# A change to a kernel

A Trainium2 kernel in Tile. Each change is traced through the code before it is run; then its result is given, and at the end why.

## The inputs

From the reference program:

~~~python
kernel_name = 'mk_macaron_d2_jaxref_r4_c1d1af'
~~~

The reference program's inputs, by name, type and shape:

~~~text
L0_attn_x: float32 [8, 1024, 256]
L0_attn_Wqkv_w: float32 [768, 256]
L0_attn_Wqkv_b: float32 [768]
L0_attn_out_w: float32 [256, 256]
L0_attn_out_b: float32 [256]
L0_attn_gamma_raw: float32 [16]
L0_ffn_w_gate: float32 [704, 256]
L0_ffn_w_up: float32 [704, 256]
L0_ffn_w_down: float32 [256, 704]
L1_attn_w_q: float32 [256, 256]
L1_attn_w_k: float32 [256, 256]
L1_attn_w_v: float32 [256, 256]
L1_attn_w_o: float32 [256, 256]
L1_attn_gate: float32 [16]
L1_attn_memories: float32 [4, 16, 16, 16]
L1_attn_memory_norms: float32 [4, 16, 16]
L1_ffn_W1: float32 [1024, 256]
L1_ffn_b1: float32 [1024]
L1_ffn_W2: float32 [256, 1024]
L1_ffn_b2: float32 [256]
~~~

## The kernel

This version passes the check below. Parts that the changes do not touch are left out, as marked.

~~~python
from contextlib import ExitStack
from types import SimpleNamespace
import concourse.bass as bass
import concourse.tile as tile
from concourse import mybir
from concourse.masks import make_identity
from concourse._compat import with_exitstack
F32 = mybir.dt.float32
F32R = mybir.dt.float32r
I32 = mybir.dt.int32
AF = mybir.ActivationFunctionType
ALU = mybir.AluOpType
AX = mybir.AxisListType
PSUM = bass.MemoryType.PSUM
P = 128
D = 256
H = 16
HD = 16
HT = 8
G = 4
TG = G * P
# ... lines 22 to 24 left out
FP4_MAGIC = 2.0**22 - 64.0
FP4_LEAST = 1.25 * FP4_MAGIC
# ... lines 27 to 54 left out
):
    nc = tc.nc
    NB, S, _ = x.shape
    NG = NB * S // TG
    GB = S // TG
    CB = S // P
    NI = w_gate.shape[0]
# ... lines 62 to 66 left out
    NHALF = NI // 2
    NW = 2 * NI // P
    x_v = x.rearrange("b s d -> (b s) d").rearrange("(g t p) d -> g p t d", t=G, p=P)
    out_v = out.rearrange("b s d -> (b s) d").rearrange("(g t p) d -> g p t d", t=G, p=P)
    const = ctx.enter_context(tc.tile_pool(name="const", bufs=1))
    xpool = ctx.enter_context(tc.tile_pool(name="xpool", bufs=1))
    xn_pool = ctx.enter_context(tc.tile_pool(name="xn_pool", bufs=1))
    ln_pool = ctx.enter_context(tc.tile_pool(name="ln_pool", bufs=2))
# ... lines 75 to 85 left out
    quarters = [(w_gate, 0), (w_up, 0), (w_gate, NHALF), (w_up, NHALF)]
    def load_rows(eng, n0, n1):
        at, end = n0 * P, n1 * P
        while at < end:
            (w, row), off = quarters[at // NHALF], at % NHALF
            n = min(NHALF - off, end - at)
# ... lines 92 to 105 left out
    X = []
    for g in range(NG):
        xg = xpool.tile([P, G, D], F32, name=f"x_{g}")
        X.append(xg)
# ... lines 110 to 116 left out
    wd_n = raw.tile([P, 2, NI], F32, name="wd_n")
    for g in range(1, NG):
        nc.sync.dma_start(out=X[g], in_=x_v[g])
# ... lines 120 to 147 left out
    ones = const.tile([P, P], F32, name="ones")
    nc.gpsimd.memset(ones, 1.0)
    tri = const.tile([P, P], F32, name="tri")
    nc.gpsimd.affine_select(
        out=tri, in_=ones, pattern=[[1, P]], compare_op=ALU.is_ge, fill=0.0, base=0,
# ... lines 153 to 155 left out
    nc.gpsimd.affine_select(
        out=blk8, in_=ones[:, 0:HT], pattern=[[-HD, HT]], compare_op=ALU.is_ge, fill=0.0, base=0,
# ... lines 158 to 164 left out
    nc.vector.tensor_reduce(
        pm, blk8.rearrange("p (h e) -> p e h", e=2), AX.X, ALU.add
# ... lines 167 to 169 left out
        def pin(ins):
            e = ins.ins.engine
            if e in last:
                tc.add_manual_dep(
                    ins.ins, last[e].name,
                    mybir.DependencyInfo(
                        mybir.DependencyClass.NoSync, mybir.DependencyReason.DATA
                    ),
                    reason="order",
                )
            if not loose:
                last[e] = ins.ins
            return ins
# ... lines 183 to 189 left out
    pin, behind = order_keeper()
    def tile_stats(xt, mv):
        st = ln_pool.tile([P, 6], F32, tag="ln_s1", name="ln_s1")
        pin(nc.vector.bn_stats(out=st, in_=xt))
        pin(nc.vector.bn_aggr(out=mv, in_=st))
    def norm_terms(mv, r, b):
        n = mv.shape[1]
        va = ln_pool.tile([P, n], F32, tag="ln_va", name="ln_va", bufs=1)
        def seed():
            pin(nc.vector.tensor_scalar(va, mv[:, :, 1], LN_EPS, None, ALU.add))
# ... lines 200 to 204 left out
            pin(nc.vector.tensor_scalar(b, mv[:, :, 0], -1.0, None, ALU.mult))
# ... lines 206 to 211 left out
    def statistics(sizes, dues):
        mv = ln_pool.tile([P, NG * G, 2], F32, tag="ln_mv", name="ln_mv")
        lr = ln_pool.tile([P, NG * G], F32, tag="ln_r", name="ln_r")
        lb = ln_pool.tile([P, NG * G], F32, tag="ln_b", name="ln_b")
        def work(g0, size):
            out = []
            for n in range(G * g0, G * (g0 + size)):
                out.append(lambda n=n: tile_stats(X[n // G][:, n % G, :], mv[:, n, :]))
            n = slice(G * g0, G * (g0 + size))
            terms = []
            def term(k):
                if not terms:
                    terms.extend(norm_terms(mv[:, n, :], lr[:, n], lb[:, n]))
# ... lines 225 to 228 left out
        for size in sizes:
            size = min(size, NG - g0)
# ... lines 231 to 238 left out
            begun, g0 = due, g0 + size
        def advance(u):
            for share in plan.get(u, ()):
                share()
        def normalize(dst, g, only=None, pin=lambda ins: ins, apart=False):
            def centred(j):
                n = G * g + j
                pin(
                    nc.scalar.activation(
                        dst[:, j, :], X[g][:, j, :], AF.Identity, bias=lb[:, n : n + 1]
                    )
                )
            def scaled(j):
                n = G * g + j
                pin(
                    nc.scalar.activation(
                        dst[:, j, :], dst[:, j, :], AF.Copy, scale=lr[:, n : n + 1]
                    )
                )
            tiles = range(G) if only is None else (only,)
            if apart:
                for j in tiles:
                    centred(j)
            for j in tiles:
                if not apart:
                    centred(j)
                scaled(j)
        return SimpleNamespace(
            mv=mv, lr=lr, first=first, advance=advance, normalize=normalize
        )
# ... lines 269 to 275 stand in the diff
            (GB + 3, 3, 4, NG), [max(0, G * (g - GB) - 3) for g in range(NG)]
        ),
    }
    begun = {}
    def begin(kind, left):
        if kind not in begun:
            ln = statistics(*PLANS[kind])
            begun[kind] = [ln, list(ln.first)]
        ln, shares = begun[kind]
        for _ in range(-(-len(shares) // left)):
            shares.pop(0)()
        if left == 1:
            xn = xn_pool.tile([P, G, D], F32, tag="xn", name="xn")
            ln.normalize(xn, 0)
            begun[kind] = (ln, xn)
    def fp4_scale(v, pool, mul, pin):
        vb = v.rearrange("p (b k) -> p b k", k=16)
        np_, nb, _ = vb.shape
        am = pool.tile([P, nb], F32, tag="q_am", name="q_am")[:np_]
        pin(nc.vector.tensor_reduce(am, vb, AX.X, ALU.max, apply_absolute_value=True))
        sc = pool.tile([P, nb], F32, tag="q_sc", name="q_sc")[:np_]
        pin(nc.vector.tensor_scalar(sc, am, -1.0 / 6.0, -1e-12, ALU.mult, ALU.min))
        rs = pool.tile([P, nb], F32, tag="q_rs", name="q_rs")[:np_]
        pin(nc.vector.tensor_scalar(rs, sc, -FP4_TIE, None, ALU.mult))
        pin(nc.vector.reciprocal(rs, rs))
        pin(mul.tensor_tensor(vb, vb, rs[:, :, None].to_broadcast([np_, nb, 16]), ALU.mult))
        return sc
    def fp4_round(v, sc, pool, mul, pin):
        vb = v.rearrange("p (b k) -> p b k", k=16)
        np_, nb, _ = vb.shape
        mg = pool.tile([P, nb * 16], F32, tag="q_mg", name="q_mg")[:np_]
        nc.scalar.activation(mg, v, AF.Abs, scale=FP4_MAGIC)
        pin(nc.vector.scalar_tensor_tensor(v, mg, FP4_LEAST, v, ALU.max, ALU.add))
        pin(nc.vector.scalar_tensor_tensor(v, mg, FP4_LEAST, v, ALU.max, ALU.subtract))
        pin(mul.tensor_tensor(vb, vb, sc[:, :, None].to_broadcast([np_, nb, 16]), ALU.mult))
    def transpose_group(src, dst, psum, tag, both_act=False, pin=lambda ins: ins):
        for k in range(2):
            pt = psum.tile([P, TG], F32, tag=tag, name="pt")
            for j in range(G):
                pin(
                    nc.tensor.transpose(
                        pt[:, j * P : (j + 1) * P], src[:, j, k * P : (k + 1) * P], ident
                    )
                )
            if k == 0 or both_act:
                nc.scalar.copy(dst[:, k, :], pt)
            else:
                pin(nc.vector.tensor_copy(dst[:, k, :], pt))
    def fp4_first(xn, mg, pool):
        v = xn.rearrange("p t d -> p (t d)")
        vb = v.rearrange("p (b k) -> p b k", k=16)
        nb = G * D // 16
        wide = [P, nb, 16]
        am = pool.tile([P, nb], F32, tag="q0_am", name="q_am")
        pin(nc.vector.tensor_reduce(am, vb, AX.X, ALU.max, apply_absolute_value=True))
        sc = pool.tile([P, nb], F32, tag="q0_sc", name="q_sc")
        pin(nc.vector.tensor_scalar(sc, am, -1.0 / 6.0, -1e-12, ALU.mult, ALU.min))
        rs = pool.tile([P, nb], F32, tag="q0_rs", name="q_rs")
# ... lines 334 to 345 stand in the diff
    with (
        tc.tile_pool(name="prep_ps", bufs=2, space=PSUM, side="right") as prep_ps,
        tc.tile_pool(name="prep_pq", bufs=1, space=PSUM, side="right") as prep_pq,
        tc.tile_pool(name="prep_q", bufs=2, side="right") as prep_q,
    ):
        qp0 = prep_pq.tile([P, 2, 512], F32, name="qp0")
        mg0 = prep_pq.tile([P, 1024], F32, name="mg0")
        mg1 = prep_pq.tile([P, 1024], F32, name="mg1")
        A0.dec = w_a0.tile([P, 4, 4, P], F32, name="dec")
        A0.gq = w_a0.tile([P, 2, P], F32, name="gq")
        A0.gk = w_a0.tile([P, H], F32, name="gk")
        A0.gs = w_a0.tile([P, 2], F32, name="gs")
        ea = prep_q.tile([P, H + 2], F32, name="ea", bufs=1)
        def log_decays():
            pin(nc.scalar.activation(gsig, gsig, AF.Sigmoid))
            pin(nc.scalar.activation(ea, A0.lng, AF.Abs))
            pin(nc.scalar.activation(ea, ea, AF.Exp, scale=-1.0))
            pin(nc.scalar.activation(ea, ea, AF.Ln, bias=1.0))
        ii = prep_q.tile([P, P], I32, name="ii", bufs=1)
        df = prep_q.tile([P, P], F32, name="df", bufs=1)
        nc.gpsimd.iota(ii, pattern=[[1, P]], base=0, channel_multiplier=-1)
        nc.gpsimd.tensor_copy(df, ii)
        nc.gpsimd.tensor_scalar(df, df, 0.0, 1.0, ALU.max, ALU.mult)
        ii2 = prep_q.tile([P, P], I32, name="ii2", bufs=1)
        tf = prep_q.tile([P, P], F32, name="tf", bufs=1)
        nc.gpsimd.iota(ii2, pattern=[[1, P]], base=1, channel_multiplier=0)
        nc.gpsimd.tensor_copy(tf, ii2)
        ii3 = prep_q.tile([P, 1], I32, name="ii3", bufs=1)
        sf = prep_q.tile([P, 1], F32, name="sf", bufs=1)
        nc.gpsimd.iota(ii3, pattern=[[0, 1]], base=P - 1, channel_multiplier=-1)
        nc.gpsimd.tensor_copy(sf, ii3)
        def factors():
            pin(nc.vector.scalar_tensor_tensor(A0.lng, A0.lng, 0.0, ea, ALU.min, ALU.subtract))
            pin(nc.scalar.activation(A0.gk, A0.lng[:, 0:H], AF.Exp, scale=sf))
            pin(nc.scalar.activation(A0.gs, A0.lng[:, H : H + 2], AF.Exp, scale=float(P)))
            for m in range(2):
                pin(
                    nc.scalar.activation(
                        A0.gq[:, m, :], tf, AF.Exp, scale=A0.lng[:, H + m : H + m + 1]
                    )
                )
        def decays(heads):
            for h in heads:
                pin(
                    nc.scalar.activation(
                        A0.dec[:, h % HT // 2, h // HT * 2 + h % 2, :], df, AF.Exp,
                        scale=A0.lng[:, h : h + 1],
                    )
                )
        def scale_part(v, bank, at, cuts):
# ... lines 396 to 399 left out
            pin(nc.vector.tensor_reduce(am, vb, AX.X, ALU.max, apply_absolute_value=True))
# ... lines 401 to 404 left out
            sc = prep_q.tile([P, nb], F32, tag="q_sc", name="q_sc", bufs=3)
            pin(nc.scalar.copy(sc, sp))
            out = []
            for b0, b1 in zip(cuts, cuts[1:]):
# ... lines 409 to 414 left out
                def magnitude(mg, part=part):
                    nm = 16 * (part.stop - part.start)
                    pin(
                        nc.scalar.activation(
                            mg[:, :nm], v[:, 16 * part.start : 16 * part.stop], AF.Abs,
                            scale=FP4_MAGIC,
                        )
                    )
                def round_part(mg, part=part, wide=wide):
                    vp = v[:, 16 * part.start : 16 * part.stop]
                    mg = mg[:, : 16 * wide[1]]
                    for op in (ALU.add, ALU.subtract):
                        pin(nc.vector.scalar_tensor_tensor(vp, mg, FP4_LEAST, vp, ALU.max, op))
                    pin(
                        nc.gpsimd.tensor_tensor(
                            vb[:, part], vb[:, part], sc[:, part, None].to_broadcast(wide),
# ... lines 431 to 433 left out
                out.append((magnitude, round_part))
# ... lines 435 to 437 left out
        def weights_turn(n0, n1):
            pts = []
            for k in range(2):
# ... lines 441 to 448 left out
                pts.append(pt)
# ... lines 450 to 453 left out
        ln = statistics(*PLANS["start"])
# ... lines 455 to 459 left out
        for share in ln.first:
            share()
        xn = xn_pool.tile([P, G, D], F32, tag="xn", name="xn")
        ln.normalize(xn, 0, pin=pin, apart=True)
        round_a(mg0)
        copied_a = weights_turn(0, 3)
        round_b(mg1)
        factors()
        decays(range(0, 3))
        ((mag_x, round_x),) = scale_part(
            xn.rearrange("p t d -> p (t d)"), 0, 128, (0, G * D // 16)
        )
        decays(range(3, 8))
        mag_x(mg0)
        copied_a()
        copied_b = weights_turn(3, 6)
        (mag_c, round_c), (mag_d, round_d) = scale_part(rows(6, NW), 1, 128, (0, 48, 80))
        decays(range(8, 12))
        mag_c(mg1)
        copied_b()
        round_x(mg0)
        mag_d(mg0)
        decays(range(12, H))
        for k in range(2):
            pt = prep_ps.tile([P, TG], F32, tag="pt", name="pt")
            for j in range(G):
                pin(
                    nc.tensor.transpose(
                        pt[:, j * P : (j + 1) * P], xn[:, j, k * P : (k + 1) * P], ident
                    )
                )
            pin(nc.scalar.copy(xt_0[:, k, :], pt))
        round_c(mg1)
        copied_c = weights_turn(6, 9)
# ... lines 494 to 499 stand in the diff
        wd_sc[c] = fp4_scale(wd_n[:, c, :], raw, nc.gpsimd, pin)
    def prep_down(c):
        fp4_round(wd_n[:, c, :], wd_sc.pop(c), raw, nc.gpsimd, pin)
    def prep_down_turn(ps, tag):
        for i, (k0, kn) in enumerate(DCH):
            pt = ps.tile([P, D], F32, tag=tag, name="ptd")
            for c in range(2):
                pin(
                    nc.tensor.transpose(
                        pt[:kn, c * P : (c + 1) * P], wd_n[:, c, k0 : k0 + kn], ident
                    )
                )
            pin(nc.scalar.copy(wd[:kn, i, :], pt[:kn, :]))
    def load_a0():
        A0.wqkv = w_a0.tile([P, 2, 3 * D], F32, name="wqkv")
        A0.ow = w_a0.tile([P, 2, D], F32, name="ow")
        A0.bq = w_a0.tile([P, 2], F32, name="bq")
        A0.bk = w_a0.tile([P, 2], F32, name="bk")
        A0.bv = w_a0.tile([P, D], F32, name="bv")
        A0.ob = w_a0.tile([P, D], F32, name="ob")
        nc.sync.dma_start(out=A0.bv, in_=wqkv_b[2 * D : 3 * D].partition_broadcast(P))
        nc.sync.dma_start(out=A0.ob, in_=out_b.partition_broadcast(P))
        A0.bqp = w_a0.tile([P, 2, 2], F32, name="bqp")
        nc.sync.dma_start(out=A0.wqkv, in_=wqkv_t.rearrange("(k p) n -> p k n", p=P))
        nc.sync.dma_start(out=A0.ow, in_=out_w_t.rearrange("(k p) n -> p k n", p=P))
        nc.sync.dma_start(out=A0.bq, in_=wqkv_b[0:D].rearrange("(m p) -> p m", p=P))
        nc.sync.dma_start(out=A0.bk, in_=wqkv_b[D : 2 * D].rearrange("(m p) -> p m", p=P))
    def prep_decay(r):
        for me in range(4):
# ... lines 529 to 535 left out
    def prep_ternary(w, raw_w, prep, ps, tag):
# ... lines 537 to 540 left out
        def sums():
            pin(
                nc.vector.tensor_reduce(
                    ab, raw_w.rearrange("p k n -> p (k n)"), AX.X, ALU.add,
# ... lines 545 to 547 left out
        def total():
            pa = ps.tile([P, 1], F32, tag=tag, name="pa")
            pin(nc.tensor.matmul(pa, lhsT=ones, rhs=ab, start=True, stop=True))
            pin(nc.vector.tensor_scalar(rc, pa, 1.0 / (P * n), 1e-8, ALU.mult, ALU.max))
            pin(nc.vector.reciprocal(rc, rc))
        def rounded(q):
# ... lines 554 to 558 left out
            pin(
                nc.vector.scalar_tensor_tensor(
                    w[:, part, :].rearrange("p k n -> p (k n)"), wf, 0.5, lo,
                    ALU.is_gt, ALU.subtract,
# ... lines 563 to 576 left out
                    memb[:, c, :, e, :], mem_d[:, c], pm[:, e : e + 1], 1.0, ALU.mult, ALU.mult
                )
        nc.gpsimd.memset(nrmb, 0.0)
        nc.gpsimd.memset(dblk, 0.0)
        for c in range(2):
            nc.gpsimd.tensor_copy(dblk[:, c, c * HT : (c + 1) * HT], blk8)
            for m in range(NM):
                nc.gpsimd.tensor_scalar(
                    nrmb[:, c, :, c, m, :], blk8.rearrange("p (r e) -> p r e", e=2),
                    nrm_d[:, c, m : m + 1], 1.0, ALU.mult, ALU.mult,
                )
        nc.vector.tensor_scalar(gneg, gsig, -1.0, 1.0, ALU.mult, ALU.add)
        nc.vector.tensor_copy(
            gsr.rearrange("p r c e -> p c r e"),
            gsig.rearrange("p (c r e) -> p c r e", c=2, e=2),
        )
    def ffn_fp4(prepare, after):
        with ExitStack() as st:
            lnp = st.enter_context(tc.tile_pool(name="f0_ln", bufs=2))
            hp = st.enter_context(tc.tile_pool(name="f0_h", bufs=3))
            ps_t = st.enter_context(tc.tile_pool(name="f0_pt", bufs=2, space=PSUM))
            ps_h = st.enter_context(tc.tile_pool(name="f0_ph", bufs=2, space=PSUM))
            ps_o = st.enter_context(tc.tile_pool(name="f0_po", bufs=1, space=PSUM))
            ps_q = st.enter_context(tc.tile_pool(name="f0_pq", bufs=1, space=PSUM))
            xts, hs, hts = {}, {}, {}
            raw_w_stack, raw_w = ExitStack(), {}
            ln, xts[0] = begun.pop("fp4")
            qp = ps_q.tile([P, 1024], F32, name="qp")
            def norm(g, tiles):
                if 0 in tiles:
# ... lines 607 to 612 stand in the diff
            def scale(v, pool, at):
                vb = v.rearrange("p (b k) -> p b k", k=16)
                _, nb, _ = vb.shape
                am, sp = qp[:, at : at + nb], qp[:, at + nb : at + 2 * nb]
                pin(nc.vector.tensor_reduce(am, vb, AX.X, ALU.max, apply_absolute_value=True))
                pin(nc.vector.tensor_scalar(sp, am, -1.0 / 6.0, -1e-12, ALU.mult, ALU.min))
                rs = pool.tile([P, nb], F32, tag="q_rs", name="q_rs")
                pin(nc.vector.tensor_scalar(rs, sp, -FP4_TIE, None, ALU.mult))
                pin(nc.vector.reciprocal(rs, rs))
                sc = pool.tile([P, nb], F32, tag="q_sc", name="q_sc")
                copies.append(lambda: pin(nc.scalar.copy(sc, sp)))
                pin(
                    nc.gpsimd.tensor_tensor(
                        vb, vb, rs[:, :, None].to_broadcast([P, nb, 16]), ALU.mult
                    )
                )
                return sc
            def magnitudes(v, mg):
                pin(nc.scalar.activation(mg, v, AF.Abs, scale=FP4_MAGIC))
            def round_(v, sc, mg):
                for op in (ALU.add, ALU.subtract):
                    pin(nc.vector.scalar_tensor_tensor(v, mg, FP4_LEAST, v, ALU.max, op))
                vb = v.rearrange("p (b k) -> p b k", k=16)
                pin(
                    nc.gpsimd.tensor_tensor(
                        vb, vb, sc[:, :, None].to_broadcast(list(vb.shape)), ALU.mult
                    )
                )
            def turn_products(xn):
                xt = lnp.tile([P, 2, TG], F32, tag="xt", name="xt")
                pts = []
                for k in range(2):
# ... lines 645 to 651 left out
                    pts.append(pt)
# ... lines 653 to 656 left out
            def products(i, q, of_up, ps):
                g, j = divmod(i, G)
                for k in range(2):
                    pin(
                        nc.tensor.matmul(
                            ps,
                            lhsT=xts[g][:, k, j * P : (j + 1) * P],
                            rhs=wgu[:, k, (2 * q + of_up) * NHALF : (2 * q + of_up + 1) * NHALF],
# ... lines 665 to 668 left out
            def gated(h, q, pg, pu):
                sg = hp.tile([P, NHALF], F32, tag="sg", name="sg")
                pin(nc.scalar.activation(sg, pg, AF.Silu))
                pin(
                    nc.vector.tensor_tensor(
                        h[:, q * NHALF : (q + 1) * NHALF], sg, pu, ALU.mult
                    )
                )
            def turn(i):
                h, _ = hs.pop(i)
                ht = hp.tile([P, len(DCH), P], F32, tag="ht", name="ht", bufs=HT_BUFS)
# ... lines 680 to 689 left out
            def down(i, ps=ps_o, tag="po"):
                g, j = divmod(i, G)
                ht = hts.pop(i)
# ... lines 693 to 701 left out
                        )
                    )
                pin(
                    nc.vector.scalar_tensor_tensor(
                        X[g][:, j, :], po, 0.5, X[g][:, j, :], ALU.mult, ALU.add
                    )
                )
            def prepared(i):
                if i in (1, 3):
                    prep_down_scale(i // 2)
                elif i in (2, 4):
                    prep_down(i // 2 - 1)
                if i == DOWN:
                    raw_stack.close()
                    load_a0()
                if i % G == 3 and i < 5 * G and i > G:
                    prep_decay(i // G - 1)
                for k, i0 in enumerate((7, 27)):
                    w = (w1, w2)[k]
                    if i == i0:
                        pool = raw_w_stack.enter_context(tc.tile_pool(name="raw_w", bufs=1))
                        raw_w[0] = pool.tile(list(w.shape), F32, name="raw_w")
                        nc.sync.dma_start(
                            out=raw_w[0], in_=(w1_t, w2_t)[k].rearrange("(k p) n -> p k n", p=P)
                        )
                        raw_w[1] = prep_ternary(w, raw_w[0], pool, ps_t, "pt")
                    if i0 < i <= i0 + 16 and i % G == i0 % G:
                        raw_w[1][(i - i0) // G - 1]()
                    if i == i0 + 16:
                        raw_w_stack.close()
# ... lines 732 to 740 stand in the diff
                    copied()
                for q in range(2):
                    if i < NT:
                        pg = ps_h.tile([P, NHALF], F32, tag="pg", name="pg", bufs=1)
                        pu = ps_h.tile([P, NHALF], F32, tag="pu", name="pu")
                        products(i, q, 0, pg)
                        if q == 1 and j == 3 and ahead:
                            xts[g + 1], copied = turn_products(xts[g + 1][0])
                        products(i, q, 1, pu)
                        gated(h, q, pg, pu)
# ... lines 751 to 778 stand in the diff
                        )
                    ln.advance(i)
                    if NT - 18 <= i < NT - 2:
                        begin(after, NT - 2 - i)
                if prepare and i == DOWN:
                    prep_down_turn(ps_t, "pt")
                if prepare and i < DOWN + 3:
                    k = 2 * (i - DOWN)
                    for n in range(max(k, 0), min(k + 2, i - 2)):
                        down(n, *((ps_t, "pt") if n % 2 else ()))
                elif 0 <= i - 3 < NT:
                    down(i - 3)
                if prepare:
                    prepared(i)
    def ffn_ternary(last, after=None):
        with ExitStack() as st:
            lnp = st.enter_context(tc.tile_pool(name="f1_ln", bufs=2))
            hp = st.enter_context(tc.tile_pool(name="f1_h", bufs=2))
            tp = st.enter_context(tc.tile_pool(name="f1_t", bufs=4))
            ps_t = st.enter_context(tc.tile_pool(name="f1_pt", bufs=2, space=PSUM))
            ps_h = st.enter_context(tc.tile_pool(name="f1_ph", bufs=4, space=PSUM))
            ps_o = st.enter_context(tc.tile_pool(name="f1_po", bufs=2, space=PSUM))
            xns, xts, hs = {}, {}, {}
            ln, xns[0] = begun.pop("ternary")
            loose.append("ternary")
            def norm(g):
                xn = xn_pool.tile([P, G, D], F32, tag="xn", name="xn")
                for j in range(G):
                    n = G * g + j
                    pin(
                        nc.vector.tensor_scalar(
                            xn[:, j, :], X[g][:, j, :], ln.mv[:, n, 0:1], ln.lr[:, n : n + 1],
                            ALU.subtract, ALU.mult,
# ... lines 812 to 814 left out
            def biased(j, g):
                xj = X[g][:, j, :]
                pin(nc.vector.tensor_tensor(xj, xj, b2h, ALU.add))
            def norm_turn(g):
                xn = xns.pop(g)
                xh = lnp.tile([P, 2, TG], F32R, tag="xh", name="xh")
                xl = lnp.tile([P, 2, TG], F32R, tag="xl", name="xl")
                for k in range(2):
# ... lines 823 to 828 left out
                    pin(
                        nc.vector.tensor_tensor(
                            xl[:, k, :], pt, xh[:, k, :].bitcast(F32), ALU.subtract
                        )
                    )
                xts[g] = (xh, xl)
            def hidden(g, between):
                xh, xl = xts.pop(g)
                hh = hp.tile([P, NF, TG], F32R, tag="hh", name="hh")
                hl = hp.tile([P, NF, TG], F32R, tag="hl", name="hl")
                for f in range(NF):
# ... lines 840 to 852 left out
                    pin(
                        nc.vector.tensor_tensor(
                            hl[:, f, :], hf, hh[:, f, :].bitcast(F32), ALU.subtract
# ... lines 856 to 861 left out
                hs[g] = (hh, hl)
            def down(g):
                hh, hl = hs.pop(g)
                for j in range(G):
# ... lines 866 to 875 left out
                    pin(
                        nc.vector.scalar_tensor_tensor(
                            X[g][:, j, :], po, 0.5, X[g][:, j, :], ALU.mult, ALU.add
                        )
                    )
                    if last and g == NG - 1:
                        nc.sync.dma_start(out=out_v[g][:, j, :], in_=X[g][:, j, :])
                if last and g < NG - 1:
                    nc.sync.dma_start(out=out_v[g], in_=X[g])
            for g in range(NG + 2):
                between = []
                if g < NG:
                    norm_turn(g)
                    if g + 1 < NG:
                        between.append(lambda: norm(g + 1))
                    between.append(lambda: ln.advance(g))
                    if after and g >= NG - 6:
                        between.append(lambda: begin(after, NG - g))
                if 0 <= g - 1 < NG:
# ... lines 895 to 898 left out
                if 0 <= g - 2 < NG:
                    down(g - 2)
            loose.pop()
    def score_products(pin, kt, qz, sc, r):
        rows = slice(32 * r, 32 * r + 32)
        for m in range(2):
            pin(
                nc.tensor.matmul(
                    sc[:, m, :], lhsT=kt[rows, m, :], rhs=qz[rows, m], start=True, stop=True
                )
            )
    def weigh_score(pin, sc, weight, ap):
        at = ap.tile([P, 4, P], F32, tag="at", name="at")
        pin(
            nc.vector.tensor_tensor(
                at, sc.rearrange("p m (e t) -> p (m e) t", e=2), weight, ALU.mult
# ... lines 915 to 917 left out
    def spaced_values(pool):
        out = []
        for n in range(4):
            vz = pool.tile([P, HT, 3, HD], F32, name=f"vz_{n}")
            nc.gpsimd.memset(vz[:, :, 1, :], 0.0)
            out.append(vz)
# ... lines 924 to 937 left out
        after = sp.tile([P, 2, 2, HD], F32, tag="state", name="state")
# ... lines 939 to 989 left out
    def attn_decay(after):
        with ExitStack() as st:
            lnp = st.enter_context(tc.tile_pool(name="a0_ln", bufs=2))
# ... lines 993 to 997 left out
            ps_s = st.enter_context(tc.tile_pool(name="a0_ps", bufs=4, space=PSUM))
            ps_m = st.enter_context(tc.tile_pool(name="a0_pm", bufs=2, space=PSUM))
            xns, proj, state, chunk, ys = {}, {}, {}, {}, {}
            ln, xns[0] = begun.pop("decay")
            vzs = spaced_values(vp)
            later = []
            def norm(g):
                xn = xn_pool.tile([P, G, D], F32, tag="xn", name="xn")
                ln.normalize(xn, g)
                xns[g] = xn
            def norm_turn(g):
                xt = lnp.tile([P, 2, TG], F32, tag="xt", name="xt")
                transpose_group(xns.pop(g), xt, ps_b, "pb", both_act=True, pin=pin)
                qz = lnp.tile([P, 2, 2, TG], F32, tag="qz", name="qz")
                qg = lnp.tile([P, 2, TG], F32, tag="qg", name="qg")
                kt = lnp.tile([P, 2, TG], F32, tag="kt", name="kt")
                proj[g] = (xt, qz, qg, kt)
            def project(g, m, of_q, ps=ps_b, tag="pb"):
# ... lines 1016 to 1019 left out
                if not of_q:
                    nc.scalar.activation(
                        kt[:, m, :], pp, AF.Identity, bias=A0.bk[:, m : m + 1], scale=QK_SCALE
                    )
                    return
                for e in range(2):
                    nc.scalar.activation(
                        qz[:, m, e, :], pp, AF.Identity,
                        bias=A0.bqp[:, e, m : m + 1], scale=pm[:, e : e + 1],
# ... lines 1029 to 1040 left out
                later.append(decayed)
# ... lines 1042 to 1083 left out
            n = NG * G
            for i in range(n + 3):
                if i == 0:
                    norm_turn(0)
                    for m in range(2):
                        for of_q in (True, False):
                            project(0, m, of_q, ps_s, "sc")
# ... lines 1091 to 1094 left out
                if i < n and j == 0:
                    pin(
                        nc.gpsimd.tensor_tensor(
                            X[g], X[g], A0.ob[:, None, :].to_broadcast([P, G, D]), ALU.add
                        )
                    )
                if 0 <= a < n:
# ... lines 1102 to 1105 left out
                    for r in range(4):
                        sc = ps_s.tile([P, 2, 2 * P], F32, tag="sc", name="sc")
                        score_products(pin, kt[:, :, cols], qz[:, :, :, cols], sc, r)
                        scs.append(sc)
                if 0 <= b < n:
                    vz_b, ats, before, qg_b = chunk.pop(b)
# ... lines 1112 to 1118 left out
                    ys[b] = yt
                if 0 <= a < n:
                    ats = [weigh_score(pin, scs[r], A0.dec[:, r], ap) for r in range(4)]
                    before = state.pop(a, None)
                    if kd is not None:
                        pst = ps_m.tile([P, 2, 2, HD], F32, tag="pm", name="pst")
                        state_products(pin, kd, vz, pst)
                        kept = None
                        if before is not None:
                            kept = sp.tile([P, 2, 2, HD], F32, tag="kept", name="kept")
                            pin(
                                nc.vector.tensor_tensor(
                                    kept, before,
                                    A0.gs[:, :, None, None].to_broadcast([P, 2, 2, HD]),
                                    ALU.mult,
                                )
                            )
                        state[i] = state_update(pin, pst, kept, sp)
                    chunk[a] = (vz, ats, before, qg)
                ahead = i < n and g + 1 < NG
                if ahead and j == 0:
                    norm_turn(g + 1)
                if i < n:
                    keys(i)
                    if ahead:
                        project(g + 1, j // 2, j % 2 == 0)
                    if j == 3 and g + 2 < NG:
                        norm(g + 2)
                    ln.advance(i)
                if n - 16 <= i < n - 4:
# ... lines 1149 to 1157 stand in the diff
                    yt = ys.pop(c)
                    po = ps_m.tile([P, D], F32, tag="pm", name="po")
                    whole(
                        pin, po,
                        [(yt[:, m, :], A0.ow[:, m, :]) for m in range(2)],
                    )
                    def added(po=po, xc=X[c // G][:, c % G, :]):
                        pin(nc.vector.tensor_tensor(xc, po, xc, ALU.add))
                    later.insert(0, added)
            settle()
    def attn_memory(after):
        with ExitStack() as st:
            lnp = st.enter_context(tc.tile_pool(name="a1_ln", bufs=2))
            bp = st.enter_context(tc.tile_pool(name="a1_b", bufs=GB + 2))
            cp = st.enter_context(tc.tile_pool(name="a1_c", bufs=2))
            ap = st.enter_context(tc.tile_pool(name="a1_at", bufs=5))
            sp = st.enter_context(tc.tile_pool(name="a1_s", bufs=3))
            vp = st.enter_context(tc.tile_pool(name="a1_v", bufs=1))
            ps_s = st.enter_context(tc.tile_pool(name="a1_ps", bufs=4, space=PSUM))
            ps_n = st.enter_context(tc.tile_pool(name="a1_pn", bufs=1, space=PSUM))
            xns, proj, sums, mix, state, chunk, ys = {}, {}, {}, {}, {}, {}, {}
            ksum, carry = {}, {}
            vzs = spaced_values(vp)
            ln, xns[0] = begun.pop("memory")
            NR = 4 * 2 * NM * 2
            NQ = NR + H
            def bank(n, shape, name):
                return ps_n.tile(shape, F32, tag=f"b{n}", name=name)
            def norm(g):
                xn = xn_pool.tile([P, G, D], F32, tag="xn", name="xn")
                ln.normalize(xn, g)
                xns[g] = xn
            def norm_turn(g, banks, both_act=True):
                xt = bp.tile([P, 2, TG], F32, tag="xt", name="xt")
                xn = xns.pop(g)
# ... lines 1193 to 1207 left out
            def project(g, m, of_q, pp):
# ... lines 1209 to 1213 left out
                ee = lnp.tile([P, TG], F32, tag="ee", name="ee")
                nc.scalar.activation(ee, pp, AF.Relu, scale=-1.0)
                nc.scalar.activation(ee, ee, AF.Exp, scale=-1.0)
# ... lines 1217 to 1226 left out
            def running_sum(g, m):
                sk = proj[g][2]
                kc = lnp.tile([P, TG], F32, tag=f"kc_{m}", name="kc", bufs=1)
                pin(
                    nc.vector.tensor_tensor_scan(
                        kc, ones[:, 0:1].to_broadcast([P, TG]), sk[:, m, :],
# ... lines 1233 to 1236 left out
                if (g + 1) % GB:
                    carry[m] = lnp.tile([P, 1], F32, tag=f"carry_{m}", name="carry")
                    nc.gpsimd.tensor_copy(carry[m], kc[:, TG - 1 : TG])
            def divisors(g, pr):
                xt, sq, sk = proj[g]
                for c in range(2):
                    nrm = nrmb[:, c].rearrange("p r c m e -> p (r c m e)")
                    for n, (w, q) in enumerate(
                        ((nrm[:, 0:32], sq[:, c, :]), (nrm[:, 32:64], sq[:, c, :]),
                         (dblk[:, c, :], ksum.pop((g, c))))
# ... lines 1247 to 1262 left out
            def weigh(b):
                gs_ = [sums.pop(b * GB + n) for n in range(GB)]
# ... lines 1265 to 1268 left out
                def total():
# ... lines 1270 to 1273 left out
                    pin(nc.vector.tensor_scalar(sb, ones[:NR, :], tot, None, ALU.mult))
# ... lines 1275 to 1279 left out
                def exponents():
                    mx = cp.tile([P, 8, 2], F32, tag="mx", name="mx")
                    pin(
                        nc.vector.tensor_reduce(
                            mx, lv.rearrange("p a m e -> p a e m"), AX.X, ALU.max
                        )
                    )
                    pin(
                        nc.vector.tensor_tensor(
                            lv, lv, mx[:, :, None, :].to_broadcast(wide), ALU.subtract
# ... lines 1290 to 1292 left out
                def shares():
                    sm = cp.tile([P, 8, 2], F32, tag="sm", name="sm")
                    pin(
                        nc.vector.tensor_reduce(
                            sm, lv.rearrange("p a m e -> p a e m"), AX.X, ALU.add
# ... lines 1298 to 1315 left out
            def keys(i, at):
# ... lines 1317 to 1342 left out
                for e in range(2):
                    nc.scalar.activation(
                        qz[:, :, e, :], sq[:, :, cols], AF.Copy, scale=pm[:, e : e + 1]
# ... lines 1346 to 1371 left out
            n = NG * G
            clamps = []
            held = {}
            for i in range(n + 5):
# ... lines 1376 to 1378 left out
                if i == 0:
                    waiting, late = [], []
                    for u in range(min(GB + 1, NG)):
                        norm_turn(u, (2, 3), False)
                        while late:
                            running_sum(*late.pop(0))
                        if u < GB and u + 1 < NG:
                            xns[u + 1] = xn_pool.tile([P, G, D], F32, tag="xn", name="xn")
                        for v in range(G if u < GB else 1):
                            pp = ps_s.tile([P, TG], F32, tag="sc", name="pq" if v % 2 else "pk")
                            waiting.append((project(u, v // 2, v % 2 == 1, pp), u, v))
                            if u < GB and u + 1 < NG:
                                nv = G * (u + 1) + v
                                pin(
                                    nc.vector.tensor_scalar(
                                        xns[u + 1][:, v, :], X[u + 1][:, v, :],
                                        ln.mv[:, nv, 0:1], ln.lr[:, nv : nv + 1],
                                        ALU.subtract, ALU.mult,
                                    )
                                )
                            if len(waiting) > 1 or u == GB:
                                elu, *at_ = waiting.pop(0)
                                elu()
                                if at_ == [u, 2]:
                                    late.append((u, 1))
                                elif at_[1] % 2 == 0:
                                    running_sum(at_[0], at_[1] // 2)
                        if u:
                            if waiting and waiting[0][1] == u - 1:
                                waiting.pop(0)[0]()
# ... lines 1409 to 1415 left out
                    if NG == GB:
                        clamps += divisors(NG - 1, bank(0, [P, TG], "pr"))
                    while clamps:
                        clamps.pop(0)()
# ... lines 1420 to 1427 left out
                def scored(r):
                    if 0 <= a < n:
                        scs[r] = ps_s.tile([P, 2, 2 * P], F32, tag="sc", name="sc")
# ... lines 1431 to 1472 left out
                divide = j == 3 and t < NG
                if divide:
                    clamps += divisors(t, bank(3, [P, TG], "pr"))
                if 0 <= a < n:
# ... lines 1477 to 1483 left out
                    before = state.pop(a, None)
                    if kd is not None:
                        grown = sp.tile([P, 2, 2, HD], F32, tag="state", name="state")
                        for e_ in range(2):
                            nc.scalar.activation(
                                grown[:, :, e_, :], pst[:, :, e_, :], AF.Copy,
                                scale=pm[:, e_ : e_ + 1],
# ... lines 1491 to 1494 left out
                if "sum" in held:
                    running_sum(*held.pop("sum"))
                if i < n and i % CB == 1:
                    mixing[3]()
                if i < n:
                    ln.advance(i)
# ... lines 1501 to 1513 left out
                if 0 <= d < n:
                    y = ys.pop(d).rearrange("p (m h) i -> p m (h i)", m=2)
                    for m in range(2):
                        pin(nc.tensor.transpose(pyt[:, m, :], y[:, m, :], ident))
                if 0 <= c < n:
                    nt, mo_c, rw_c = chunk.pop(c)
# ... lines 1520 to 1540 left out
                if clamps:
                    clamps.pop(0)()
# ... lines 1543 to 1546 left out
                if i < n and last < NG:
# ... lines 1548 to 1553 left out
                def output():
                    yt = ys.pop(e)
                    po = bank(1, [P, D], "po")
                    whole(pin, po, [(yt[:, m, :], wo[:, m, :]) for m in range(2)])
                    xe = X[e // G][:, e % G, :]
# ... lines 1559 to 1567 left out
                if i < n and j == 2 and t + 1 < NG:
# ... lines 1569 to 1577 left out
                if i < n and j == 1 and t + 1 < NG:
# ... lines 1579 to 1582 left out
    attn_decay("fp4")
# ... lines 1584 to 1633 left out
~~~

## The check

Each version is built for the chip and then run in the instruction-level simulator with its race detector on. The run must end, and the outputs must be finite and agree with the reference within bounds. A version can fail by a data race, a semaphore race, a deadlock, NaN or inf, wrong values, a read of memory that it has not written, or a refusal by the build. The simulator fills memory that was never written with NaN and refuses most reads of bytes that still belong to an earlier tile. Tile gives a tile its slot at its first write; tiles of one tag take their slots in the order in which the code first writes them, while other ready work may be reordered; a deadlock over slots is found when the kernel is built. The race detector takes semaphore waits and drains, with what follows from them, as order. Queue order serves between TensorE's matmuls and transposes, except in the row-tile case below; on another engine it does not order a compute instruction's write after an earlier compute instruction's read, whatever the distance. It also counts as data races, when nothing orders them, two engines on one PSUM bank and 32-partition quadrant, reads included; two matmuls from different row tiles of one tiling mode into one bank and quadrant; and two Pool instructions in which different Q7 cores both read or both write the same 16 partitions, the cores being counted from each operand's start partition. A wait on an engine's compute instruction covers its earlier compute instructions. Most reads of SBUF or PSUM bytes last written under another tensor's name are refused, padding included.

## Change 1, to the kernel above

~~~diff
--- before.py
+++ after.py
@@ -269,7 +269,7 @@
     NT = NG * G
     PLANS = {
         "start": ((2, 1, 1, 4, 4, 4), [max(0, G * (g - 1)) for g in range(NG)]),
-        "fp4": ((2, 4, 4, 4, 2), [max(0, G * (g - 1)) for g in range(NG)]),
+        "fp4": ((2, 1, 1, 4, 4, 4), [max(0, G * (g - 1)) for g in range(NG)]),
         "decay": ((2, 2, 4, 4, 4), [max(0, G * g - 5) for g in range(NG)]),
         "ternary": ((2, 2, 4, 4, 4), [max(0, g - 1) for g in range(NG)]),
         "memory": (
@@ -334,12 +334,13 @@
         pin(nc.vector.tensor_scalar(rs, sc, -FP4_TIE, None, ALU.mult))
         pin(nc.vector.reciprocal(rs, rs))
         nc.gpsimd.tensor_tensor(vb, vb, rs[:, :, None].to_broadcast(wide), ALU.mult)
-        nc.scalar.activation(mg, v, AF.Abs, scale=FP4_MAGIC)
+        def magnitudes():
+            nc.scalar.activation(mg, v, AF.Abs, scale=FP4_MAGIC)
         def round_it():
             for op in (ALU.add, ALU.subtract):
                 pin(nc.vector.scalar_tensor_tensor(v, mg, FP4_LEAST, v, ALU.max, op))
             nc.gpsimd.tensor_tensor(vb, vb, sc[:, :, None].to_broadcast(wide), ALU.mult)
-        return round_it
+        return magnitudes, round_it
     wgu = w_f0.tile([P, 2, 2 * NI], F32, name="wgu")
     xt_0 = raw.tile([P, 2, TG], F32, name="xt_0")
     wd = w_f0.tile([P, len(DCH), D], F32, name="wd")
@@ -494,6 +495,7 @@
         round_d(mg0)
         copied_c()
         weights_turn(9, NW)()
+        pin(nc.scalar.activation(ea[:, 0:1], ones[:, 0:1], AF.Silu))
         begun["fp4"] = (ln, xt_0)
     wd_sc = {}
     def prep_down_scale(c):
@@ -607,6 +609,7 @@
                     xts[g] = xn_pool.tile([P, G, D], F32, tag="xn", name="xn")
                 for n in tiles:
                     ln.normalize(xts[g], g, n, pin)
+            halves = []
             copies = []
             DOWN = 5
             HT_BUFS = DOWN if prepare else 3
@@ -732,9 +735,22 @@
                 if i == 44:
                     with behind():
                         prep_memory()
+            xn1 = lnp.tile([P, G, D], F32, tag="xn1", name="xn1", bufs=1)
+            for j in range(G):
+                n = G + j
+                pin(
+                    nc.vector.tensor_scalar(
+                        xn1[:, j, :], X[1][:, j, :], ln.mv[:, n, 0:1], ln.lr[:, n : n + 1],
+                        ALU.subtract, ALU.mult,
+                    )
+                )
+            v1 = xn1.rearrange("p t d -> p (t d)")
+            sc1 = fp4_scale(v1, lnp, nc.gpsimd, pin)
+            xts[1] = (xn1,)
             for i in range(NT + 3):
                 g, j = divmod(i, G)
                 ahead = g + 1 < NG
+                quantize = ahead and g > 0
                 h = hp.tile([P, NI], F32, tag="h", name="h") if i < NT else None
                 if i == 0 and not prepare:
                     xts[0], copied = turn_products(xts[0])
@@ -751,28 +767,40 @@
                     if q == 0:
                         if copies:
                             copies.pop(0)()
-                        if i < NT and j == 1 and ahead:
+                        if i < NT and j == 1 and quantize:
                             norm(g + 1, (2,))
                     elif i < NT and j == 3 and ahead:
                         copied()
-                    if 0 < i <= NT and q == (1 if j == 3 else 0):
+                    if 0 < i < NT and q == (1 if j == 3 else 0):
                         magnitudes(hs[i - 1][0], qp[:, 0:NI])
-                if i < NT and ahead and j < 2:
+                    if i == NT - 1:
+                        half = h[:, q * NHALF : (q + 1) * NHALF]
+                        halves.append((half, scale(half, hp, NI + q * NHALF // 8)))
+                    if i == NT:
+                        half, sc = halves.pop(0)
+                        mg = qp[:, q * NHALF : (q + 1) * NHALF]
+                        magnitudes(half, mg)
+                        round_(half, sc, mg)
+                if i == 0:
+                    mg = lnp.tile([P, G * D], F32, tag="q_mg", name="q_mg", bufs=1)
+                    magnitudes(v1, mg)
+                    round_(v1, sc1, mg)
+                if i < NT and quantize and j < 2:
                     norm(g + 1, ((0, 1), (3,))[j])
-                if i < NT and j == 2 and ahead:
+                if i < NT and j == 2 and quantize:
                     copies.pop(0)()
                     xn, sc = xts[g + 1]
                     v = xn.rearrange("p t d -> p (t d)")
                     mg = lnp.tile([P, G * D], F32, tag="q_mg", name="q_mg", bufs=1)
                     magnitudes(v, mg)
                     round_(v, sc, mg)
-                if 0 < i <= NT:
+                if 0 < i < NT:
                     round_(*hs[i - 1], qp[:, 0:NI])
                 if 0 <= i - 2 < NT:
                     turn(i - 2)
                 if i < NT:
-                    hs[i] = (h, scale(h, hp, NI))
-                    if j == 1 and ahead:
+                    hs[i] = (h, scale(h, hp, NI) if i < NT - 1 else None)
+                    if j == 1 and quantize:
                         xn = xts[g + 1]
                         xts[g + 1] = (
                             xn, scale(xn.rearrange("p t d -> p (t d)"), lnp, NI + 88)
@@ -1149,9 +1177,11 @@
                     begin(after, n - 4 - i)
                 if i == n - 3:
                     mg = lnp.tile([P, 2, TG], F32, tag="kt", name="mg")
-                    round_it = fp4_first(
+                    magnitudes, round_it = fp4_first(
                         begun["fp4"][1], mg.rearrange("p k n -> p (k n)"), cp
                     )
+                if i == n - 2:
+                    magnitudes()
                 if i == n - 1:
                     round_it()
                 if 0 <= c < n:
~~~

### Trace

**Step 1. Hunks in order.**
- H1: `PLANS["fp4"]` sizes become (2,1,1,4,4,4). This affects the statistics shares.
- H2, H8: `fp4_first` returns `magnitudes, round_it`. In `attn_decay` the Abs into `mg` (tag `kt`, pool a0_ln) moves from i = n-3 to n-2.
- H3: a Silu on ScalarE from `ones[:, 0:1]` into `ea[:, 0:1]`.
- H4: a list `halves`.
- H5: before the FFN loop, tile `xn1` (f0_ln, bufs=1), four VectorE normalizations of group 1, `fp4_scale` in lnp (tags q_am, q_sc, q_rs), and `xts[1] = (xn1,)`. Adds the flag `quantize`.
- H6/H7: group 1 is rounded at i = 0. The old quantizing path runs only for g > 0. The last hidden tile (NT-1) is scaled and rounded in two halves through `halves`, `copies`, `qp` and tag q_sc of hp.

**Step 2. Plan sizes.** Does the plan still cover all groups? The old sizes sum to 2+4+4+4+2 = 16 and the new ones to 2+1+1+4+4+4 = 16, the same tuple as "start". The first size is 2 in both, so the first share covers groups 0 and 1. The lines that build `first` are left out, but the "start" call runs all of `ln.first`, and `begin` pops all shares by left == 1. The new reads of `ln.mv[:, n, 0:1]` and `ln.lr[:, n:n+1]` for n = 4..7 therefore follow group 1's statistics. Groups 2 and 3 are now separate shares. Their first users are norm(2) at i = 4 and norm(3) at i = 8, and the dues are 4 and 8. The "start" plan already carries these sizes and dues in a loop that normalized no later than this one does.

**Step 3. Silu warm-up.** `ea` is an SBUF tile, written before by `log_decays` and read by `factors()`. The Silu overwrites column 0 after `factors()` in program order, and Tile adds the wait for the write after the VectorE read. `ones` is filled by memset. No later reader of `ea` is printed. Closed.

**Step 4. Deferred Abs in attn_decay.** At i = n-3 the closure is made, and the GpSimd multiply on xn runs. At n-2 `magnitudes()` is the first write of `mg`, and at n-1 `round_it()` reads it. No new `kt` tile appears after the last `norm_turn(g + 1)`, since `ahead` requires g+1 < NG, so moving the first write crosses no other tile of the tag. The names stay bound across loop trips. Both the read of v and the later VectorE writes are tracked. Closed.

**Step 5. xn1 and its quantization.** `xn1` is [128,4,256] fp32, 4096 bytes per partition. The tensor_scalar operands are SBUF with [P,1] fp32 scalars, which VectorE accepts. `fp4_scale` gives am, sc, rs of 64 columns. q_sc and q_rs have 64-column users in lnp already, and q_am is new at 2 × 256 bytes. Growth is 4608 bytes. The total cannot be formed because other pools are left out, so a small risk stays.

`sc` is written directly by VectorE here, not through `copies`. At i = 0 `mg` (q_mg, bufs=1) is written, and `round_` reads it with `sc1`. At i = 3, q = 1, `turn_products(xts[1][0])` gets `xn1`; the one-element tuple suffices. The next q_mg is at i = 6, after that use. GpSimd touches only SBUF. Nothing wrong in order here.

**Step 6. Later groups.** At i = 4 (g = 1, j = 0) `norm(2, (0,1))` contains 0, so it makes the tile. At i = 5 tile 2 comes in q = 0 and tile 3 after the loop, and then the scale runs. At i = 6 it is rounded, and at i = 7 turned. For g = 0 neither norm nor round runs. Consistent.

**Step 7. Sizes of the halves.** `weights_turn(9, NW)` and the cut at 80 blocks over rows 6..NW, 16 blocks each, give NW = 11, NI = 704, NHALF = 352. A half has nb = 22. `NI + q * NHALF // 8` is 704 and 748. Each half uses 44 columns, ending at 748 and 792, inside 1024. The magnitudes use 0..352 and 352..704. No overlap of columns. The two banks of `qp` are shared by VectorE and ScalarE, and Tile orders pairs on one bank within a tensor.

**Step 8. Is `copies` in step?** `scale` defers the write of `sc`: `copies.append(lambda: pin(nc.scalar.copy(sc, sp)))`. Pops happen at `if q == 0: if copies: copies.pop(0)()` and at j == 2 under quantize.
- i = 0: the end appends h0. i = 1: q0 pops h0, and the end appends h1.
- i = 5: q0 pops h4, and the end appends h5 and xn(2). i = 6: q0 pops h5, the j == 2 branch pops xn(2), and the end appends h6.
- i = NT-1: q0 pops h(NT-2), leaving the list empty. Then the new block appends half 0, and in q1 it appends half 1. The end stores `(h, None)` and appends nothing. The list holds [half 0, half 1].

**Step 9. Trip i = NT.** At q = 0, `copies.pop(0)()` copies half 0's sc. `halves.pop(0)` gives half 0, and `round_` reads a written sc. Fine.

At q = 1, does anything write half 1's sc? The branch `if q == 0` is not taken, and the `elif` needs i < NT and would only call `copied()`. No pop occurs. Then `half, sc = halves.pop(0)` yields half 1, and `round_(half, sc, mg)` issues the GpSimd `tensor_tensor(vb, vb, sc[...])`, which reads an SBUF tile nothing has written. Its copy is popped only at i = NT+1, q = 0.

Could the `quantize` pop rescue it? It needs i < NT. Do `turn` or `down` pop it? Their printed parts do not touch `copies`, they run after the q loop in this trip, and their elided lines are not guessed at. The copy stands after its reader in program order, so the tracker sees a read followed by a write and cannot place the copy first.

**Step 10. What the read meets.** The tile gets its slot only at its first write, which stands behind the read. The bytes under sc are either never written or belong to an earlier q_sc tile of hp. In both cases the value is not that tile's. This arises in the first FFN call already, at its last hidden tile, on every schedule.

**Step 11. Weighing.** Certain: the missing second pop, giving a read of an unwritten scale tile. Merely possible: SBUF space for 4608 more bytes. If the read were let through as NaN, NaN would follow in the last hidden tile, but the read itself is met first. The forecast is a refused read of the second half's `sc` at i = NT.

Verdict before the run: it reads memory that it has not written, or goes out of bounds (chance of passing: 4 in 100).

### Result

The version read memory that it had not written, or went out of bounds.

~~~text
RuntimeError: Attempt to read data for sbuf tensor q_sc_4504 (id: 658) accessed memory that's potentially conflicting with
  - q_sc_4402 (line 625, id: 644)
~~~

## Trying a fix

Steps 9 and 10 found it: `q_sc_4504` (id 658) fits the second half's `sc`; line 625 belongs to `q_sc_4402` (id 644), the earlier holder of those bytes. A repair can pop the second copy before that half's `round_`; beside `halves.pop(0)` both queues advance together.

~~~diff
--- before.py
+++ after.py
@@ -778,4 +778,6 @@
                         halves.append((half, scale(half, hp, NI + q * NHALF // 8)))
                     if i == NT:
+                        if q == 1:
+                            copies.pop(0)()
                         half, sc = halves.pop(0)
                         mg = qp[:, q * NHALF : (q + 1) * NHALF]
~~~

At i = NT the `q == 0` branch pops the first half's copy and the new line pops the second, so each scale is written before its reader and `copies` ends empty. The copy reads `qp` columns 770 to 791, which the magnitudes in 0 to 703 leave alone. Three `q_sc` slots suffice, since older scales have had their readers. A fault that the refused read hid, later in the kernel, remains the main risk. Chance of passing: 88 in 100.

The patched version passed the check.

The run confirms that the missing second pop on trip NT was the fault, and no second fault shows; the patched version was not run on a chip. The patch cures: the second half's scale is copied before `round_` multiplies by it. It gives up no part of the change and adds only the order which that reader needs. By the code's order, dropping `q == 0` from the pop's condition on trip NT would also serve; that was not run. No run tested any hunk alone.

## Why change 1 failed

A tile gets its slot only at its first write, and the check refuses most reads of bytes that still belong to an earlier tile; the rule is the check's own, and the message applies it.

Before the change the last hidden tile was scaled whole, so one deferred copy waited at i = NT. The pop under `if q == 0` issued it, and `round_` stood after the loop over q.

A chip would be harmed too (not run): by the code's order the multiply comes before the copy and would use another tile's scales.

The trace in hindsight. Step 9 decided it. The message agrees, the patched version passes with the second half's pop brought forward from trip NT+1 to trip NT, and steps 7 and 8 recount correctly.

Step 1 is false in "H2, H8": the diff has seven hunks, and the `attn_decay` one is the seventh. Its "H6/H7" is false in the same way: those changes are the sixth hunk alone. Nothing later depends on either.

Step 10 left open "either never written or belong to an earlier q_sc tile"; the message settles on the earlier tile. The space doubt of 4608 bytes is settled as well, since the failing version was built and the patched version keeps the same tiles. Step 2 rested on left-out lines for how shares are placed, and step 9 on the left-out parts of `turn` and `down`.

To carry over. When one item of a software pipeline is split into parts, and each part queues a deferred write, follow the queue's pushes and pops trip by trip, the drain trips included, and check that each pop comes before the reader of that part. Equal totals do not show it: here the second pop came, one trip too late.
